# A change to a kernel

A Trainium2 kernel in Tile. Each change is traced through the code before it is run; then its result is given, and at the end why.

## The inputs

The reference program's inputs, by name, type and shape:

~~~text
x: float32 [16, 128, 256]
ctx_2048: float32 [16, 128, 256]
mask_BxS2_bk0: bool [16, 128]
L0_xattn_wq: float32 [256, 256]
L0_xattn_bq: float32 [256]
L0_xattn_wkv: float32 [512, 256]
L0_xattn_bkv: float32 [512]
L0_xattn_wp: float32 [256, 256]
L0_xattn_bp: float32 [256]
L0_ffn_attn_norm_w: float32 [256]
L0_ffn_q_w: float32 [2048, 256]
L0_ffn_k_w: float32 [512, 256]
L0_ffn_v_w: float32 [512, 256]
L0_ffn_o_w: float32 [256, 2048]
L0_ffn_q_norm_w: float32 [128]
L0_ffn_k_norm_w: float32 [128]
L0_ffn_ffn_norm_w: float32 [256]
L0_ffn_gate_w: float32 [8, 256]
L0_ffn_wg: float32 [8, 176, 256]
L0_ffn_wu: float32 [8, 176, 256]
L0_ffn_wd: float32 [8, 256, 176]
L1_ffn_w_gate: float32 [1024, 256]
L1_ffn_w_up: float32 [1024, 256]
L1_ffn_w_down: float32 [256, 1024]
L1_ffn_subln_weight: float32 [1024]
L2_xattn_q_w: float32 [256, 256]
L2_xattn_q_b: float32 [256]
L2_xattn_k_w: float32 [256, 256]
L2_xattn_k_b: float32 [256]
L2_xattn_v_w: float32 [256, 256]
L2_xattn_v_b: float32 [256]
L2_xattn_k_img_w: float32 [256, 256]
L2_xattn_k_img_b: float32 [256]
L2_xattn_v_img_w: float32 [256, 256]
L2_xattn_v_img_b: float32 [256]
L2_xattn_o_w: float32 [256, 256]
L2_xattn_o_b: float32 [256]
L2_xattn_norm_q_w: float32 [256]
L2_xattn_norm_k_w: float32 [256]
L2_xattn_norm_k_img_w: float32 [256]
L2_ffn_A: float32 [64, 16, 256]
L2_ffn_B: float32 [64, 256, 16]
L2_ffn_W: float32 [256, 256]
L2_ffn_bias: float32 [256]
L3_xattn_Wq: float32 [256, 256]
L3_xattn_bq: float32 [256]
L3_xattn_Wkv: float32 [256, 512]
L3_xattn_bkv: float32 [512]
L3_xattn_Wp: float32 [256, 256]
L3_xattn_bp: float32 [256]
L3_ffn_gate_w: float32 [8, 256]
L3_ffn_expert_gate: float32 [8, 176, 256]
L3_ffn_expert_up: float32 [8, 176, 256]
L3_ffn_expert_down: float32 [8, 256, 176]
L3_ffn_shared_gate: float32 [352, 256]
L3_ffn_shared_up: float32 [352, 256]
L3_ffn_shared_down: float32 [256, 352]
~~~

## The kernel

This version passes the check below. Parts that the changes do not touch are left out, as marked.

~~~python
from contextlib import contextmanager
import numpy as np
import concourse.bacc as bacc
import concourse.bass as bass
import concourse.tile as tile
from concourse import mybir
from concourse.bass_utils import run_bass_kernel_spmd
from concourse.masks import make_identity
F32 = mybir.dt.float32
BF16 = mybir.dt.bfloat16
F16 = mybir.dt.float16
I16 = mybir.dt.int16
U8 = mybir.dt.uint8
U32 = mybir.dt.uint32
AF = mybir.ActivationFunctionType
ALU = mybir.AluOpType
AX = mybir.AxisListType
PSUM = bass.MemoryType.PSUM
P = 128
NT = 16
D = 256
NH = 16
T = NT * P
MAGIC = 12582912.0
LN255 = 5.541263545158426
NEG = -1e30
class Net:
    def __init__(self, tc, pools, ins, out):
        self.tc, self.nc, self.i, self.out = tc, tc.nc, ins, out
        self.const, self.small = pools
        self.small0 = self.small
        self.ps = self.tag = None
        self.setup()
    def setup(self):
        nc, i = self.nc, self.i
        c = self.const
        self.ident = c.tile([P, P], F32, name="ident")
        make_identity(nc, self.ident)
        self.identb = c.tile([P, P], BF16, name="identb")
        nc.vector.tensor_copy(self.identb, self.ident)
        self.mhalf = c.tile([P, NH], F32, name="mhalf")
        nc.gpsimd.memset(self.mhalf, -0.5)
        self.unmagic = c.tile([P, 1], F32, name="unmagic")
        nc.gpsimd.memset(self.unmagic, -MAGIC)
        self.ones = c.tile([P, P], F32, name="ones")
        nc.gpsimd.memset(self.ones, 1.0)
        self.hmask = c.tile([P, 8], F32, name="hmask")
# ... lines 48 to 52 left out
        self.iota = c.tile([P, 64], F32, name="iota")
        nc.gpsimd.iota(self.iota, pattern=[[1, 64]], base=0, channel_multiplier=0,
                       allow_small_or_imprecise_dtypes=True)
        self.causal = c.tile([P, P], F32, name="causal")
# ... lines 57 to 59 left out
        self.x = [c.tile([P, D], F32, name=f"x{t}", tag=f"x{t}") for t in range(NT)]
        self.ctxT = c.tile([P, 2, T], F32, name="ctxT")
    def load_x(self):
        for t in range(NT):
            self.nc.sync.dma_start(self.x[t], self.i["x"][t])
            if t % 4 == 1:
                g = t // 4
                self.nc.sync.dma_start(
                    self.ctxT[:, :, g * 512:(g + 1) * 512],
                    self.i["ctxT"][:, g * 512:(g + 1) * 512].rearrange("(c p) t -> p c t", p=P))
    def load(self, name, shape, tag, pattern=None, dtype=F32, pool=None, src=None, **kw):
        t = (pool or self.w).tile(shape, dtype, name=f"w_{name}", tag=tag)
        a = self.i[name] if src is None else src
        self.nc.sync.dma_start(t, a.rearrange(pattern, **kw) if pattern else a)
        return t
    def rows(self, name, tag, cols=None):
        a = self.i[name]
        if cols is not None:
            a = a[cols]
        n = a.shape[0]
        t = self.w.tile([P, n], F32, name=f"r_{name}", tag=tag)
        self.nc.sync.dma_start(t, a.partition_broadcast(P))
        return t
    def cols(self, name, tag):
        n = self.i[name].shape[0] // P
        t = self.w.tile([P, n], F32, name=f"c_{name}", tag=tag)
        self.nc.sync.dma_start(t, self.i[name].rearrange("(c p) -> p c", p=P))
        return t
    @contextmanager
    def stream(self, name, bufs=2, small=3, tag=None):
        with (self.tc.tile_pool(name=name, bufs=bufs) as pool,
              self.tc.tile_pool(name=f"{name}_s", bufs=small) as sm):
            yield pool, sm, tag or name
    def side_by_side(self, starts):
        running, step = [], 0
        while running or any(k >= step for k in starts):
            running += [(st, make(self.enter(st))) for st, make in starts.get(step, ())]
            still = []
            for st, gen in running:
                self.enter(st)
                try:
                    next(gen)
                    still.append((st, gen))
                except StopIteration:
                    pass
            running, step = still, step + 1
    def run_all(self, gen):
        for _ in gen:
            pass
    def enter(self, stream):
        pool, self.small, self.tag = stream
        return pool
    def s(self, n=1, name="sm", dtype=F32):
        return self.small.tile([P, n], dtype, name=name, tag=f"{name}{n}")
    @contextmanager
    def psum(self, **bufs):
        with self.tc.tile_pool(name="psum", bufs=1, space=PSUM) as self.ps:
            self.bufs = bufs
            yield
            self.ps = None
    def bank(self, shape, tag, name, dtype=F32):
        return self.ps.tile(shape, dtype, name=name, tag=tag, bufs=self.bufs[tag])
    def mm(self, shape, name="mm", dtype=F32):
        return self.bank(shape, self.tag or "mm", name, dtype)
    def tp(self, shape, name="tp", dtype=F32):
        return self.bank(shape, self.tag or ("tp" if "tp" in self.bufs else "mm"), name, dtype)
    def sc(self, shape, name="sc", dtype=F32):
        return self.bank(shape, "sc", name, dtype)
    def rpow(self, out, in_, scale, eps):
        nc = self.nc
        n = out.shape[-1]
        v = self.s(n, "rp")
        nc.gpsimd.tensor_scalar(v, in_, scale, eps, ALU.mult, ALU.add)
        nc.gpsimd.tensor_tensor(out, v, self.mhalf[:, :n], ALU.pow)
    def layernorm(self, t, pool):
        nc = self.nc
        st = self.small.tile([P, 6], F32, name="ln_st", tag="ln_st")
        nc.vector.bn_stats(st, self.x[t])
        mv = self.small.tile([P, 2], F32, name="ln_mv", tag="ln_mv")
        nc.vector.bn_aggr(mv, st)
        r = self.s(1, "ln_r")
        self.rpow(r, mv[:, 1:2], 1.0, 1e-5)
        h = pool.tile([P, D], F32, name="ln_h", tag="ln_h")
        nc.vector.tensor_scalar(h, self.x[t], mv[:, 0:1], r, ALU.subtract, ALU.mult)
        return h
    def sumsq(self, in_, pool, n=D, junk=None):
        if junk is None:
            junk = pool.tile([P, n], F32, name="sq_junk", tag="sq_junk")
        ss = self.s(1, "ss")
        self.nc.scalar.activation(junk, in_, AF.Square, accum_out=ss)
        return ss
    def transposed(self, src, n, pool, name, scale=None, shift=None, dtype=F32, tag=None, bufs=None, act=False):
        nc = self.nc
        out = pool.tile([P, n, P], dtype, name=name, tag=tag or name, **({"bufs": bufs} if bufs else {}))
        for j0 in range(0, n, 4):
            m = min(4, n - j0)
            ps = self.tp([P, m, P])
            for j in range(m):
                nc.tensor.transpose(ps[:, j, :], src[:, (j0 + j) * P:(j0 + j + 1) * P], self.ident)
            if act and scale is not None:
                for j in range(m):
                    nc.scalar.activation(out[:, j0 + j, :], ps[:, j, :], AF.Identity,
                                         scale=scale[:, j0 + j:j0 + j + 1])
            elif act and shift is not None:
                nc.scalar.activation(out[:, j0:j0 + m, :], ps, AF.Identity, bias=self.unmagic)
            elif act:
                nc.scalar.copy(out[:, j0:j0 + m, :], ps)
            elif scale is not None:
                for j in range(m):
                    nc.vector.tensor_scalar(out[:, j0 + j, :], ps[:, j, :],
                                            scale[:, j0 + j:j0 + j + 1], None, ALU.mult)
            elif shift is not None:
                nc.vector.tensor_scalar(out[:, j0:j0 + m, :], ps, shift, None, ALU.add)
            elif (j0 // 4) % 2 == 0:
                nc.scalar.copy(out[:, j0:j0 + m, :], ps)
            else:
                nc.vector.tensor_copy(out[:, j0:j0 + m, :], ps)
        return out
    def matmul_acc(self, ps, pairs):
        n = len(pairs)
        for j, (a, b) in enumerate(pairs):
            self.nc.tensor.matmul(ps, a, b, start=(j == 0), stop=(j == n - 1))
    def quant(self, src, n, pool, name, floor=1e-8, act=False):
        nc = self.nc
        am = self.s(1, "am")
        nc.vector.tensor_reduce(am, src, AX.X, ALU.max, apply_absolute_value=True)
        sc = self.s(1, "qs")
        nc.vector.tensor_scalar(sc, am, 1.0 / 127.0, floor, ALU.mult, ALU.max)
        r = self.s(1, "qr")
        nc.vector.reciprocal(r, sc)
        v = pool.tile([P, n], F32, name="qv", tag=f"qv{n}")
        nc.vector.tensor_scalar(v, src, r, MAGIC, ALU.mult, ALU.add)
        return sc, self.transposed(v, n // P, pool, name, shift=-MAGIC, dtype=BF16, act=act)
    def attention(self, qT, kT, v, scale, pool, per_row=False):
        nc = self.nc
        av = self.bank([P, NH, 17], "av", "av")
        for g in range(4):
            oc, hs = g // 2, slice(4 * (g % 2), 4 * (g % 2) + 4)
            kx = pool.tile([P, 4, P], F32, name="kx", tag="kx", bufs=2)
            nc.gpsimd.tensor_tensor(kx, kT[oc].unsqueeze(1).to_broadcast([P, 4, P]),
                                    self.hmask[:, hs].unsqueeze(2).to_broadcast([P, 4, P]), ALU.mult)
            ps = self.mm([P, 4, P], "scores")
            nc.tensor.matmul(ps, qT[:, oc, :], kx, start=True, stop=True)
            mx = self.s(4, "mx")
            nc.vector.tensor_reduce(mx, ps, AX.X, ALU.max, negate=per_row)
            p = pool.tile([P, 4, P], F32, name="p", tag="p", bufs=2)
            if per_row:
                nc.vector.tensor_scalar(mx, mx, scale, None, ALU.mult)
                for h in range(4):
                    nc.scalar.activation(p[:, h, :], ps[:, h, :], AF.Exp, bias=mx[:, h:h + 1], scale=scale)
            else:
                nc.vector.tensor_tensor(p, ps, mx.unsqueeze(2).to_broadcast([P, 4, P]), ALU.subtract)
                nc.scalar.activation(p, p, AF.Exp, scale=scale)
            yield
            pT = self.transposed(p.rearrange("p h k -> p (h k)"), 4, pool, "pT", bufs=1 if per_row else 2)
            for h in range(4):
                nc.tensor.matmul(av[:, 4 * g + h, :], pT[:, h, :], v[:, 4 * g + h, :], start=True, stop=True)
        rz = self.s(NH, "rz")
        nc.vector.reciprocal(rz, av[:, :, 16])
        o = pool.tile([P, NH, 16], F32, name="o", tag="o")
        nc.vector.tensor_tensor(o, av[:, :, 0:16], rz.unsqueeze(2).to_broadcast([P, NH, 16]), ALU.mult)
        return o.rearrange("p h d -> p (h d)")
    def values(self, ps, bias, pool):
        v = pool.tile([P, NH, 17], F32, name="v", tag="v", bufs=2)
        self.nc.gpsimd.memset(v[:, :, 16:17], 1.0)
        self.nc.vector.tensor_tensor(v[:, :, 0:16], ps.rearrange("p (h d) -> p h d", d=16),
                                     bias.rearrange("p (h d) -> p h d", d=16), ALU.add)
        return v
    def quant_weight(self, name, pool, tag):
        nc = self.nc
        w = self.load(name, [P, 2, D], "x1", "(c p) i -> p c i", p=P)
        am = self.s(2, "wam")
        nc.vector.tensor_reduce(am, w, AX.X, ALU.max, apply_absolute_value=True)
        s = self.s(2, "ws")
        nc.vector.tensor_scalar(s, am, 1.0 / 127.0, 1e-8, ALU.mult, ALU.max)
        r = self.s(2, "wr")
        nc.vector.reciprocal(r, s)
        v = pool.tile([P, 2, D], F32, name="wv", tag="wv")
        wT = self.w.tile([P, 2, D], BF16, name=f"{name}T", tag=f"{tag}T")
        sb = self.w.tile([P, D], F32, name=f"{name}s", tag=f"{tag}s")
        bc = pool.tile([P, 2, P], F32, name="wbc", tag="wbc")
        ps = self.tp([P, 2, D], "wtp")
        pb = self.mm([P, D], "wsb")
        for oc in range(2):
            nc.vector.tensor_scalar(v[:, oc, :], w[:, oc, :], r[:, oc:oc + 1], MAGIC, ALU.mult, ALU.add)
            for ic in range(2):
                nc.tensor.transpose(ps[:, ic, oc * P:(oc + 1) * P], v[:, oc, ic * P:(ic + 1) * P], self.ident)
            nc.vector.tensor_scalar(bc[:, oc, :], self.ones, s[:, oc:oc + 1], None, ALU.mult)
            nc.tensor.matmul(pb[:, oc * P:(oc + 1) * P], bc[:, oc, :], self.ident, start=True, stop=True)
        nc.vector.tensor_scalar(wT, ps, -MAGIC, None, ALU.add)
        nc.vector.tensor_copy(sb, pb)
        return wT, sb
    def l0_xattn_weights(self):
        w = {}
        with self.tc.tile_pool(name="l0x_q", bufs=1) as pool:
            w["q"], w["sq"] = self.quant_weight("L0_xattn_wq", pool, "l0q")
            w["p"], w["sp"] = self.quant_weight("L0_xattn_wp", pool, "l0p")
        w["kv"] = self.load("L0_xattn_wkvT", [P, 2, 512], "x2", "(c p) o -> p c o", p=P)
        w["bq"], w["bp"] = self.rows("L0_xattn_bq", "b0"), self.rows("L0_xattn_bp", "b1")
        w["bv"] = self.rows("L0_xattn_bkv", "b2", slice(D, 2 * D))
        w["bk"] = self.cols("L0_xattn_bkv", "bc0")
        return w
    def l0_xattn(self, t, w, pool):
        nc = self.nc
        ctx = [self.ctxT[:, ic, t * P:(t + 1) * P] for ic in range(2)]
        ps = self.mm([P, 2, P], "kT")
        for oc in range(2):
            self.matmul_acc(ps[:, oc, :], [(w["kv"][:, ic, oc * P:(oc + 1) * P], ctx[ic]) for ic in range(2)])
        kT = pool.tile([P, 2, P], F32, name="kT", tag="kT", bufs=2)
        for oc in range(2):
            nc.scalar.activation(kT[:, oc, :], ps[:, oc, :], AF.Identity, bias=w["bk"][:, oc:oc + 1])
        ps = self.mm([P, D])
        self.matmul_acc(ps, [(ctx[ic], w["kv"][:, ic, D:]) for ic in range(2)])
        v = self.values(ps, w["bv"], pool)
        h = self.layernorm(t, pool)
        sx, hT = self.quant(h, D, pool, "hT")
        yield
        ps = self.mm([P, D])
        self.matmul_acc(ps, [(hT[:, ic, :], w["q"][:, ic, :]) for ic in range(2)])
        q = pool.tile([P, D], F32, name="q", tag="q")
        nc.vector.scalar_tensor_tensor(q, ps, sx, w["sq"], ALU.mult, ALU.mult)
        nc.gpsimd.tensor_tensor(q, q, w["bq"], ALU.add)
        qT = self.transposed(q, 2, pool, "qT")
        yield
        o = yield from self.attention(qT, [kT[:, oc, :] for oc in range(2)], v, 0.25, pool)
        so, oT = self.quant(o, D, pool, "oT")
        ps = self.mm([P, D])
        self.matmul_acc(ps, [(oT[:, ic, :], w["p"][:, ic, :]) for ic in range(2)])
        y = pool.tile([P, D], F32, name="y", tag="q")
        nc.vector.scalar_tensor_tensor(y, ps, so, w["sp"], ALU.mult, ALU.mult)
        nc.gpsimd.tensor_tensor(self.x[t], self.x[t], w["bp"], ALU.add)
        nc.gpsimd.tensor_tensor(self.x[t], self.x[t], y, ALU.add)
    def moe_weights(self, layer, ne):
        n, tail = divmod(ne * 176, P)
        wgu = self.load(f"{layer}_wgu", [P, 2, ne, 352], "mgu", "(c p) (e n) -> p c e n", p=P, n=352)
        wd = self.w.tile([P, n + (tail > 0), D], F32, name=f"w_{layer}_wd", tag="md")
        src = self.i[f"{layer}_wd"]
        self.nc.sync.dma_start(wd[:, :n, :], src[:n * P].rearrange("(c p) d -> p c d", p=P))
        if tail:
            self.nc.sync.dma_start(wd[:tail, n, :], src[n * P:])
        gate = self.load(f"{layer}_gateT", [P, 2, 8], "gate", "(c p) e -> p c e", p=P)
        return gate, wgu, wd
    def moe(self, hT, weights, ne, eps, pool, abufs=2):
        nc = self.nc
        gate, wgu, wd = weights
        inner = 176
        width = ne * inner
        ps = self.mm([P, 8], "logits")
        self.matmul_acc(ps, [(hT[:, ic, :], gate[:, ic, :]) for ic in range(2)])
        nm = self.s(1, "nm")
        nc.vector.tensor_reduce(nm, ps, AX.X, ALU.max, negate=True)
        p, z = self.s(8, "gp"), self.s(1, "gz")
        nc.scalar.activation(p, ps, AF.Exp, bias=nm, accum_out=z)
        rz = self.s(1, "grz")
        nc.vector.reciprocal(rz, z)
        nc.vector.tensor_scalar(p, p, rz, None, ALU.mult)
        top = self.s(8, "gtop")
        nc.vector.max(top, p)
        idx = self.s(8, "gidx", U32)
        nc.vector.max_index(idx, top, p)
        fidx = self.s(2, "gfidx")
        nc.vector.tensor_copy(fidx, idx[:, :2])
        den, w = self.s(1, "gden"), self.s(2, "gw")
        nc.vector.tensor_scalar(den, top[:, 0:1], top[:, 1:2], eps, ALU.add, ALU.add)
        nc.vector.reciprocal(den, den)
        nc.vector.tensor_scalar(w, top[:, :2], den, 0.5, ALU.mult, ALU.mult)
        comb, one = pool.tile([P, ne], F32, name="comb", tag="comb"), self.s(8, "gone")
        nc.vector.tensor_scalar(comb[:, :8], self.iota[:, :8], fidx[:, 0:1], w[:, 0:1], ALU.is_equal, ALU.mult)
        nc.vector.tensor_scalar(one, self.iota[:, :8], fidx[:, 1:2], w[:, 1:2], ALU.is_equal, ALU.mult)
        nc.vector.tensor_tensor(comb[:, :8], comb[:, :8], one, ALU.add)
        if ne > 8:
            nc.gpsimd.memset(comb[:, 8:], 0.5)
        n, tail = divmod(width, P)
        act = pool.tile([P, (n + (tail > 0)) * P], F32, name="act", tag="act", bufs=abufs)
        if tail:
            nc.gpsimd.memset(act[:, width:], 0.0)
        for e in range(ne):
            if e % 2 == 0:
                yield
            gu = self.mm([P, 2 * inner], "gu")
            self.matmul_acc(gu, [(hT[:, ic, :], wgu[:, ic, e, :]) for ic in range(2)])
            a = pool.tile([P, inner], F32, name="ma", tag="ma")
            nc.scalar.activation(a, gu[:, :inner], AF.Tanh, scale=0.5)
            nc.vector.scalar_tensor_tensor(a, a, 1.0, gu[:, :inner], ALU.add, ALU.mult)
            nc.vector.scalar_tensor_tensor(act[:, e * inner:(e + 1) * inner], a, comb[:, e:e + 1], gu[:, inner:],
                                           ALU.mult, ALU.mult)
        yield
        aT = self.transposed(act, n + (tail > 0), pool, "actT", bufs=abufs)
        out = self.mm([P, D], "moe")
        pairs = [(aT[:, c, :], wd[:, c, :]) for c in range(n)]
        if tail:
            pairs.append((aT[:tail, n, :], wd[:tail, n, :]))
        self.matmul_acc(out, pairs)
        return out
    def l0_ffn_weights(self, pool):
        nc, w = self.nc, {}
        w["q"] = self.load("L0_ffn_qT", [P, 2, 2048], "wa", "(c p) n -> p c n", p=P)
        w["kv"] = self.load("L0_ffn_kvT", [P, 2, 1024], "wc", "(c p) n -> p c n", p=P)
        w["o"] = self.load("L0_ffn_oT", [P, 16, D], "wb", "(c p) n -> p c n", p=P)
        w["an"], w["fn"] = self.cols("L0_ffn_attn_norm_w", "bc1"), self.cols("L0_ffn_ffn_norm_w", "bc2")
        qn, kn = self.rows("L0_ffn_q_norm_w", "b3"), self.rows("L0_ffn_k_norm_w", "b4")
        cs = self.load("rope", [P, 2, 64], "rope", pool=pool)
        ct, st = (pool.tile([P, 2, P], F32, name=n, tag=n) for n in ("ct", "st"))
        for j, n in enumerate((qn, kn)):
            for a in range(2):
                lo, hi = slice(64 * a, 64 * a + 64), slice(64 * (1 - a), 64 * (1 - a) + 64)
                nc.gpsimd.tensor_tensor(ct[:, j, lo], n[:, lo], cs[:, 0, :], ALU.mult)
                nc.gpsimd.tensor_tensor(st[:, j, lo], n[:, hi], cs[:, 1, :], ALU.mult)
        nc.gpsimd.tensor_scalar(st[:, :, :64], st[:, :, :64], -1.0, None, ALU.mult)
        w["ct"], w["st"] = ct, st
        w["moe"] = self.moe_weights("L0_ffn", 8)
        return w
    def rotated(self, ps, w, j, pool):
        nc = self.nc
        x = ps.rearrange("p (h d) -> p h d", d=P)
        rot = pool.tile([P, 4, P], F32, name="rot", tag="rot")
        nc.scalar.activation(rot, x, AF.Square)
        s, n = self.s(4, "s4"), self.s(4, "n4")
        nc.vector.tensor_reduce(s, rot, AX.X, ALU.add)
        self.rpow(n, s, 1.0 / P, 1e-6)
        r = pool.tile([P, 4, P], F32, name="r", tag="r")
        rot = pool.tile([P, 4, P], F32, name="rot", tag="rot")
        ct, st = (w[c][:, j, :].unsqueeze(1).to_broadcast([P, 4, P]) for c in ("ct", "st"))
        nc.vector.tensor_tensor(r, x, ct, ALU.mult)
        nc.vector.tensor_tensor(rot[:, :, :64], x[:, :, 64:], st[:, :, :64], ALU.mult)
        nc.vector.tensor_tensor(rot[:, :, 64:], x[:, :, :64], st[:, :, 64:], ALU.mult)
        nc.gpsimd.tensor_tensor(r, r, rot, ALU.add)
        return r, n
    def l0_keys(self, t, w, tiles, pool):
        nc = self.nc
        h = self.layernorm(t, pool)
        hn = pool.tile([P, D], F32, name="hn", tag="hn")
        ss, n = self.sumsq(h, pool, junk=hn), self.s(1, "n")
        self.rpow(n, ss, 1.0 / D, 1e-6)
        nc.vector.tensor_scalar(hn, h, n, None, ALU.mult)
        hT = self.transposed(hn, 2, pool, "hT", scale=w["an"])
        yield
        ps = self.bank([P, 512], "aq", "k")
        self.matmul_acc(ps, [(hT[:, c, :], w["kv"][:, c, :512]) for c in range(2)])
        r, n = self.rotated(ps, w, 1, pool)
        nc.gpsimd.tensor_tensor(r, r, n.unsqueeze(2).to_broadcast([P, 4, P]), ALU.mult)
        ps = self.bank([P, 512], "aq", "v")
        self.matmul_acc(ps, [(hT[:, c, :], w["kv"][:, c, 512:]) for c in range(2)])
        v = pool.tile([P, 512], F32, name="v", tag="v")
        nc.scalar.copy(v, ps)
        yield
        kT = self.transposed(r.rearrange("p h d -> p (h d)"), 4, pool, "kT")
        tiles[t] = h, hT, kT, v
    def l0_group(self, t, g, w, tiles, pool):
        nc = self.nc
        h, hT, kT, v = tiles[t]
        ps = self.bank([P, 512], "aq", "q")
        self.matmul_acc(ps, [(hT[:, c, :], w["q"][:, c, g * 512:(g + 1) * 512]) for c in range(2)])
        r, n = self.rotated(ps, w, 0, pool)
        qs, nb, z, rz = self.s(4, "qs"), self.s(4, "nb"), self.s(4, "z"), self.s(4, "rz")
        nc.gpsimd.tensor_scalar(qs, n, P ** -0.5, None, ALU.mult)
        qT = self.transposed(r.rearrange("p h d -> p (h d)"), 4, pool, "qT")
        yield
        ps = self.bank([P, 4, P], "as", "scores")
        for j in range(4):
            nc.tensor.matmul(ps[:, j, :], qT[:, j, :], kT[:, g, :], start=True, stop=True)
        s = pool.tile([P, 4, P], F32, name="s", tag="s")
        nc.vector.tensor_tensor(s, ps, self.causal.unsqueeze(1).to_broadcast([P, 4, P]), ALU.add)
        nc.vector.tensor_reduce(nb, s, AX.X, ALU.max, negate=True)
        nc.vector.tensor_tensor(nb, nb, qs, ALU.mult)
        for j in range(4):
            nc.scalar.activation(s[:, j, :], s[:, j, :], AF.Exp, bias=nb[:, j:j + 1],
                                 scale=qs[:, j:j + 1], accum_out=z[:, j:j + 1])
        nc.vector.reciprocal(rz, z)
        nc.gpsimd.tensor_tensor(s, s, rz.unsqueeze(2).to_broadcast([P, 4, P]), ALU.mult)
        yield
        pT = self.transposed(s.rearrange("p h k -> p (h k)"), 4, pool, "pT")
        ps = self.mm([P, 4, P], "oT")
        nc.tensor.matmul(ps, v[:, g * P:(g + 1) * P], pT, start=True, stop=True)
        oT = pool.tile([P, 4, P], F32, name="oT", tag="oT", bufs=1)
        nc.scalar.copy(oT, ps)
        if g == 0:
            tiles["proj"] = self.bank([P, D], "ap", "oproj")
        proj = tiles["proj"]
        for j in range(4):
            c = 4 * g + j
            nc.tensor.matmul(proj, oT[:, j, :], w["o"][:, c, :], start=(c == 0), stop=(c == 15))
        if g == 3:
            hid = tiles["hid", t] = pool.tile([P, D], F32, name="hid", tag="hid")
            nc.vector.tensor_tensor(hid, proj, h, ALU.add)
            nc.gpsimd.tensor_tensor(self.x[t], self.x[t], hid, ALU.add)
    def l0_moe(self, t, w, tiles, pool):
        nc = self.nc
        hid = tiles["hid", t]
        hn = pool.tile([P, D], F32, name="hn", tag="hn")
        ss, n = self.sumsq(hid, pool, junk=hn), self.s(1, "n")
        self.rpow(n, ss, 1.0 / D, 1e-6)
        nc.vector.tensor_scalar(hn, hid, n, None, ALU.mult)
        hT = self.transposed(hn, 2, pool, "hT", scale=w["fn"])
        out = yield from self.moe(hT, w["moe"], 8, 1e-9, pool, 1)
        nc.vector.tensor_tensor(self.x[t], out, self.x[t], ALU.add)
    @contextmanager
    def l0_weights(self, pool):
        self.tag = "x"
        yield self.l0_xattn_weights(), self.l0_ffn_weights(pool)
    def l0(self):
        with self.tc.tile_pool(name="l0w", bufs=1) as wp, self.psum(x=1, av=1, aq=1, a=1, **{"as": 1}, ap=1, m=2), self.l0_weights(wp) as (wx, wf), (
                self.stream("x", bufs=1, small=2)) as sx, self.stream("a") as sa, self.stream("m", small=2) as sm:
            tiles = {}
            starts = {}
            for t in range(NT):
                starts.setdefault(4 * t, []).append((sx, lambda p, t=t: self.l0_xattn(t, wx, p)))
                starts.setdefault(4 * t + 8, []).append((sa, lambda p, t=t: self.l0_keys(t, wf, tiles, p)))
                for g in range(4):
                    starts.setdefault(4 * t + 11 + g, []).append(
                        (sa, lambda p, t=t, g=g: self.l0_group(t, g, wf, tiles, p)))
                starts.setdefault(4 * t + 17, []).append((sm, lambda p, t=t: self.l0_moe(t, wf, tiles, p)))
            self.side_by_side(starts)
        self.tag, self.small = None, self.small0
    def l1_xattn(self, t, pool):
        nc = self.nc
        ctx = pool.tile([P, D], F32, name="ctx", tag="ctx", bufs=2)
        nc.sync.dma_start(ctx, self.i["ctx"][t])
        mask = pool.tile([P, P], U8, name="mask", tag="mask", bufs=2)
        nc.sync.dma_start(mask, self.i["mask"][t].partition_broadcast(P))
        m, neg = (pool.tile([P, P], F32, name=n, tag=n) for n in ("m", "neg"))
        nc.gpsimd.tensor_copy(m, mask)
        nc.gpsimd.tensor_scalar(neg, m, -1.0, -NEG, ALU.add, ALU.mult)
        valid = self.s(1, "valid")
        nc.vector.tensor_reduce(valid, m, AX.X, ALU.max)
        h = self.layernorm(t, pool)
        hT = self.transposed(h, 2, pool, "hT")
        yield
        ps = self.mm([P, P], "scores")
        self.matmul_acc(ps, [(hT[:, c, :], self.ctxT[:, c, t * P:(t + 1) * P]) for c in range(2)])
        s = pool.tile([P, P], F32, name="s", tag="s")
        nc.vector.scalar_tensor_tensor(s, ps, D ** -0.5, neg, ALU.mult, ALU.add)
        nm, z, rz = self.s(1, "nm"), self.s(1, "z"), self.s(1, "rz")
        nc.vector.tensor_reduce(nm, s, AX.X, ALU.max, negate=True)
        nc.scalar.activation(s, s, AF.Exp, bias=nm, accum_out=z)
        nc.vector.reciprocal(rz, z)
        nc.vector.tensor_tensor(rz, rz, valid, ALU.mult)
        yield
        pT = self.transposed(s, 1, pool, "pT")
        ps = self.mm([P, D], "read")
        nc.tensor.matmul(ps, pT[:, 0, :], ctx, start=True, stop=True)
        nc.vector.scalar_tensor_tensor(self.x[t], ps, rz, self.x[t], ALU.mult, ALU.add)
    W1 = 1024
    def l1_ffn_weights(self):
        nc, W = self.nc, self.W1
        w = {"subln": self.rows("L1_ffn_subln_weight", "subln")}
        with self.tc.tile_pool(name="l1r", bufs=1) as pool:
            raw = [self.load("L1_ffn_gateT", [P, 2, W], "ra", "(c p) n -> p c n", p=P, pool=pool),
                   self.load("L1_ffn_upT", [P, 2, W], "rb", "(c p) n -> p c n", p=P, pool=pool),
                   self.load("L1_ffn_downT", [P, 8, D], "rc", "(c p) n -> p c n", p=P, pool=pool)]
            sums = self.s(3, "wsum")
            for j, r in enumerate(raw):
                nc.vector.tensor_reduce(sums[:, j:j + 1], r, AX.XY, ALU.add, apply_absolute_value=True)
            ps = self.mm([P, 3], "wtot")
            nc.tensor.matmul(ps, self.ones, sums, start=True, stop=True)
            mean = w["mean"] = self.w.tile([P, 3], F32, name="wmean", tag="wmean")
            nc.vector.tensor_scalar(mean, ps, 1.0 / (W * D), 1e-5, ALU.mult, ALU.max)
            r = self.s(3, "wr")
            nc.vector.reciprocal(r, mean)
            for j, (n, v) in enumerate(zip(("gate", "up", "down"), raw)):
                eng = nc.gpsimd if j == 1 else nc.vector
                w[n] = self.w.tile(list(v.shape), BF16, name=f"tern{j}", tag=f"tern{j}")
                eng.tensor_scalar(v, v, r[:, j:j + 1], 1.0, ALU.mult, ALU.min)
                eng.tensor_scalar(v, v, -1.0, MAGIC, ALU.max, ALU.add)
                nc.scalar.activation(w[n], v, AF.Identity, bias=self.unmagic)
        return w
    def l1_ffn(self, t, w, pool):
        nc, W, mean = self.nc, self.W1, w["mean"]
        h = self.layernorm(t, pool)
        sx, hT = self.quant(h, D, pool, "hT", 1e-5 / 127.0, act=True)
        cg, cu = self.s(1, "cg"), self.s(1, "cu")
        nc.vector.tensor_scalar(cg, sx, mean[:, 0:1], None, ALU.mult)
        nc.vector.tensor_scalar(cu, sx, mean[:, 1:2], None, ALU.mult)
        yield
        a = pool.tile([P, W], F32, name="a", tag="a")
        ss = self.s(2, "ss")
        for j, n in enumerate(range(0, W, 512)):
            gate, up = self.bank([P, 512], "w", "gate"), self.bank([P, 512], "w", "up")
            for ps, m in ((gate, w["gate"]), (up, w["up"])):
                self.matmul_acc(ps, [(hT[:, c, :], m[:, c, n:n + 512]) for c in range(2)])
            r = pool.tile([P, 512], F32, name="relu", tag="relu")
            nc.scalar.activation(r, gate, AF.Relu, scale=cg)
            nc.scalar.activation(r, r, AF.Square)
            nc.vector.scalar_tensor_tensor(a[:, n:n + 512], up, cu, r, ALU.mult, ALU.mult)
            junk = pool.tile([P, 512], BF16, name="junk", tag="junk")
            nc.scalar.activation(junk, a[:, n:n + 512], AF.Square, accum_out=ss[:, j:j + 1])
            nc.gpsimd.tensor_tensor(a[:, n:n + 512], a[:, n:n + 512], w["subln"][:, n:n + 512], ALU.mult)
        yield
        sm, n = self.s(1, "sm"), self.s(1, "n")
        nc.vector.tensor_reduce(sm, ss, AX.X, ALU.add)
# ... lines 550 to 557 left out
        nc.vector.tensor_scalar(a, a, r, MAGIC, ALU.mult, ALU.add)
        yield
        aT = self.transposed(a, 8, pool, "aT", shift=-MAGIC, dtype=BF16, act=True)
        ps = self.mm([P, D], "down")
        self.matmul_acc(ps, [(aT[:, c, :], w["down"][:, c, :]) for c in range(8)])
        nc.vector.scalar_tensor_tensor(self.x[t], ps, cd, self.x[t], ALU.mult, ALU.add)
    def l2_xattn_weights(self):
        w = {n: self.load(f"L2_xattn_{n}T", [P, 2, k * D], f"x2{n}", "(c p) n -> p c n", p=P)
             for n, k in (("q", 1), ("kv", 2), ("o", 1))}
        for n, b in (("qb", "q"), ("kb", "k_img"), ("vb", "v_img"), ("ob", "o")):
            w[n] = self.rows(f"L2_xattn_{b}_b", f"x2{n}")
        w["qn"], w["kn"] = self.cols("L2_xattn_norm_q_w", "x2qn"), self.cols("L2_xattn_norm_k_img_w", "x2kn")
        return w
    def l2_xattn(self, t, w, pool):
        nc = self.nc
# ... lines 573 to 575 left out
        k = pool.tile([P, D], F32, name="k", tag="k")
# ... lines 577 to 580 left out
        h = self.layernorm(t, pool)
        yield
        hT = self.transposed(h, 2, pool, "hT")
        ps = self.mm([P, D], "q")
        self.matmul_acc(ps, [(hT[:, c, :], w["q"][:, c, :]) for c in range(2)])
        q = pool.tile([P, D], F32, name="q", tag="q")
# ... lines 587 to 590 left out
        nc.gpsimd.tensor_scalar(qs, qs, 0.25, None, ALU.mult)
        yield
        qT = self.transposed(q, 2, pool, "qT", scale=w["qn"], act=True)
        o = yield from self.attention(qT, [kT[:, c, :] for c in range(2)], v, qs, pool, True)
        oT = self.transposed(o, 2, pool, "oT")
        ps = self.mm([P, D], "out")
# ... lines 597 to 600 left out
    def l2_ffn_weights(self):
        return {"a": self.load("L2_ffn_AT", [P, 2, self.A2 * self.R2], "f2a", "(c p) n -> p c n", p=P),
                "b": self.load("L2_ffn_B", [P, 8, D], "f2b", "(c p) n -> p c n", p=P),
                "w": self.load("L2_ffn_WT", [P, 2, D], "f2w", "(c p) n -> p c n", p=P),
                "bias": self.rows("L2_ffn_bias", "f2bias")}
    def l2_ffn(self, t, w, pool):
        nc = self.nc
        A, R, K, H = self.A2, self.R2, 4, 32
# ... lines 609 to 611 left out
        nc.gpsimd.tensor_tensor(self.x[t], self.x[t], w["bias"], ALU.add)
        yield
        ss = self.s(A, "ss")
        vecs = []
        for j, a in enumerate(halves):
# ... lines 617 to 620 left out
            sq = pool.tile([P, H, R], F32, name="sq", tag="sq", bufs=2)
# ... lines 622 to 629 left out
        for k in range(1, K):
            nc.vector.scalar_tensor_tensor(routes, self.iota, fidx[:, k:k + 1], routes, ALU.is_equal, ALU.add)
        yield
        rb = routes.unsqueeze(2).to_broadcast([P, A, R])
        z = pool.tile([P, A, R], F32, name="z", tag="z")
# ... lines 635 to 639 left out
        nc.gpsimd.tensor_tensor(z, rb, v.unsqueeze(1).to_broadcast([P, A, R]), ALU.mult)
        yield
        zT = self.transposed(z.rearrange("p a r -> p (a r)"), 8, pool, "zT", act=True)
        ps = self.mm([P, D], "out")
# ... lines 644 to 646 left out
    def quant_heads(self, src, pool):
        nc = self.nc
        v = src.rearrange("p (h d) -> p h d", d=16)
        am, sc, r = self.s(NH, "ham"), self.s(NH, "hs"), self.s(NH, "hr")
        nc.vector.tensor_reduce(am, v, AX.X, ALU.max, apply_absolute_value=True)
        nc.vector.tensor_scalar(sc, am, 1.0 / 127.0, 1e-8, ALU.mult, ALU.max)
        nc.vector.reciprocal(r, sc)
        nc.gpsimd.tensor_tensor(v, v, r.unsqueeze(2).to_broadcast([P, NH, 16]), ALU.mult)
        nc.gpsimd.tensor_scalar(src, src, MAGIC, None, ALU.add)
        return v, sc
    def transposed_heads(self, src, out):
        ps = self.tp([P, 8, P], "htp", BF16)
        for j in range(8):
            self.nc.tensor.transpose(ps[:, j, :], src[:, 2 * j:2 * j + 2, :].rearrange("p h d -> p (h d)"), self.identb)
        self.nc.scalar.copy(out, ps)
    def l3_weights(self):
        w = {n: self.load(f"L3_xattn_{k}", [P, 2, D], f"x3{n}", "(c p) n -> p c n", p=P)
             for n, k in (("q", "Wq"), ("o", "Wp"))}
        w["qb"], w["ob"] = self.rows("L3_xattn_bq", "x3qb"), self.rows("L3_xattn_bp", "x3ob")
        w["k"] = [self.w.tile([P, 8, T // 2], BF16, name=f"kst{j}", tag=f"kst{j}") for j in range(2)]
        w["v"] = self.w.tile([P, NT, D], BF16, name="v_int", tag="v_int")
        w["sv"] = self.w.tile([P, 2], F32, name="sv", tag="sv")
        return w
    def l3_kv_weights(self):
        return {"kv": self.load("L3_xattn_Wkv", [P, 2, 2 * D], "x3kv", "(c p) n -> p c n", p=P),
                "kb": self.rows("L3_xattn_bkv", "x3kb", slice(0, D)), "vb": self.cols("L3_xattn_bkv", "x3vb")}
    def l3_keys(self, t, w, w3, pool):
# ... lines 674 to 676 left out
        k = pool.tile([P, D], F32, name="k", tag="k")
        nc.vector.tensor_tensor(k, ps, w["kb"], ALU.add)
        kh, sk = self.quant_heads(k, pool)
        nc.gpsimd.tensor_scalar(k, k, -MAGIC, None, ALU.add)
        yield
        nc.gpsimd.tensor_tensor(kh, kh, sk.unsqueeze(2).to_broadcast([P, NH, 16]), ALU.mult)
        parts = pool.tile([P, NH, 64], BF16, name="parts", tag="parts")
        nc.gpsimd.memset(parts[:, :, 48:], 0.0)
        for j in range(3):
            nc.vector.tensor_copy(parts[:, :, 16 * j:16 * j + 16], kh)
            if j < 2:
                nc.vector.tensor_tensor(kh, kh, parts[:, :, 16 * j:16 * j + 16], ALU.subtract)
        yield
        a, b = divmod(t * P, T // 2)
        self.transposed_heads(parts, w3["k"][a][:, :, b:b + P])
    def l3_values(self, w, w3, pool):
        nc = self.nc
        am, r, am1 = self.s(8, "vam"), self.s(2, "vr"), self.s(2, "vam1")
        def piece(oc, n):
            ps = self.mm([P, 512], "vT")
            self.matmul_acc(ps, [(w["kv"][:, c, D + oc * P:D + (oc + 1) * P], self.ctxT[:, c, n:n + 512])
                                 for c in range(2)])
            vT = pool.tile([P, 512], F32, name="vT", tag="vT")
            nc.scalar.activation(vT, ps, AF.Identity, bias=w["vb"][:, 2 + oc:3 + oc])
            return vT
        for j in range(8):
            vT = piece(j // 4, 512 * (j % 4))
            nc.vector.tensor_reduce(am[:, j:j + 1], vT, AX.X, ALU.max, apply_absolute_value=True)
            yield
        nc.vector.tensor_reduce(am1, am.rearrange("p (o n) -> p o n", o=2), AX.X, ALU.max)
        nc.vector.tensor_scalar(w3["sv"], am1, 1.0 / 127.0, 1e-8, ALU.mult, ALU.max)
        nc.vector.reciprocal(r, w3["sv"])
        for j in range(8):
# ... lines 710 to 712 left out
            vi = pool.tile([P, 4, P], BF16, name="vi", tag="vi")
            nc.gpsimd.tensor_scalar(vi.rearrange("p j t -> p (j t)"), vT, -MAGIC, None, ALU.add)
            yield
            ps = self.tp([P, 4, P], "vtp", BF16)
            for i in range(4):
                nc.tensor.transpose(ps[:, i, :], vi[:, i, :], self.identb)
            nc.scalar.copy(w3["v"][:, t:t + 4, oc * P:(oc + 1) * P], ps)
    def middle(self, w3):
        with (self.tc.tile_pool(name="w1", bufs=1) as self.w, self.psum(e=1, w=3, x=2, av=1, f=1)):
# ... lines 722 to 738 left out
    def l3_xattn(self, w3):
        nc, tc = self.nc, self.tc
        qw, ow, qb, ob, kst, v, sv = (w3[n] for n in ("q", "o", "qb", "ob", "k", "v", "sv"))
        LAG = 4
        E = mybir.EngineType
        with (tc.tile_pool(name="l3x", bufs=2) as pool, tc.tile_pool(name="l3p", bufs=3) as pp,
              tc.tile_pool(name="l3t", bufs=LAG + 1) as tp):
            st = {}
            def norm(t):
                s = self.small.tile([P, 6], F32, name="ln_st", tag="ln_st")
                nc.vector.bn_stats(s, self.x[t])
                mv = self.small.tile([P, 2], F32, name="ln_mv", tag="ln_mv")
                nc.vector.bn_aggr(mv, s)
                r = self.s(1, "ln_r")
                self.rpow(r, mv[:, 1:2], 1.0, 1e-5)
                st["mv"], st["r"] = mv, r
            def norm_apply(t):
                st["h"] = pool.tile([P, D], F32, name="ln_h", tag="ln_h")
                nc.vector.tensor_scalar(st["h"], self.x[t], st["mv"][:, 0:1], st["r"], ALU.subtract, ALU.mult)
            def turn_h(t):
                st["hT"] = self.transposed(st["h"], 2, pool, "hT")
            def project_q(t):
                st["q"] = self.mm([P, D], "q")
                self.matmul_acc(st["q"], [(st["hT"][:, c, :], qw[:, c, :]) for c in range(2)])
            def bias_q(t):
                q = pool.tile([P, D], F32, name="q", tag="q")
# ... lines 765 to 774 left out
                qi = pool.tile([P, NH, 64], BF16, name="qi", tag="qi")
# ... lines 776 to 779 left out
            def turn_q(t):
                st["qT", t] = pool.tile([P, 8, P], BF16, name="qT", tag="qT")
                self.transposed_heads(st["qi"], st["qT", t])
            def divide(t):
                rz, z = self.s(NH, "rz"), st.pop(("z", t))
                nc.vector.tensor_reduce(rz, z, AX.X, ALU.add)
                nc.vector.reciprocal(rz, rz)
                nc.vector.tensor_scalar(rz, rz, 2.0 ** 24, None, ALU.mult)
                st["o"] = pool.tile([P, NH, 16], F32, name="o", tag="o")
                nc.vector.tensor_tensor(st["o"], st.pop(("av", t)), rz.unsqueeze(2).to_broadcast([P, NH, 16]), ALU.mult)
                nc.gpsimd.tensor_tensor(self.x[t], self.x[t], ob, ALU.add)
            def turn_o(t):
                ps = st["oTp"] = self.mm([P, 2, P], "oTp")
                o = st["o"].rearrange("p h d -> p (h d)")
                for c in range(2):
                    nc.tensor.transpose(ps[:, c, :], o[:, c * P:(c + 1) * P], self.ident)
            def scale_o(t):
                st["oT"] = pool.tile([P, 2, P], F32, name="oT", tag="oT")
                for c in range(2):
                    nc.vector.tensor_scalar(st["oT"][:, c, :], st["oTp"][:, c, :], sv[:, c:c + 1], None, ALU.mult)
            def project_o(t):
                st["out"] = self.mm([P, D], "out")
                self.matmul_acc(st["out"], [(st["oT"][:, c, :], ow[:, c, :]) for c in range(2)])
            def residual(t):
                nc.vector.tensor_tensor(self.x[t], st["out"], self.x[t], ALU.add)
            def scores(u, q):
                t, hd = divmod(u, NH)
                j, rows = hd // 2, slice(64 * (hd % 2), 64 * (hd % 2) + 64)
                ps = st["s", u, q] = self.bank([P, 512], "piece", "piece")
                nc.tensor.matmul(ps, st["qT", t][rows, j, :], kst[q // 2][rows, j, 512 * (q % 2):512 * (q % 2) + 512],
                                 start=True, stop=True)
            def peak(u, q):
                if q == 0:
                    st["nm", u] = self.s(4, "nm")
                nc.vector.tensor_reduce(st["nm", u][:, q:q + 1], st["s", u, q], AX.X, ALU.max, negate=True)
            def exponentials(u):
                t, hd = divmod(u, NH)
                if hd == 0:
                    st["z", t] = pool.tile([P, NH, 4], F32, name="z", tag="z")
# ... lines 819 to 821 left out
                p = pp.tile([P, T], I16, name="p", tag="p")
# ... lines 823 to 825 left out
                pT = st["pT", u] = tp.tile([P, NT, P], I16, name="pT", tag="pT")
                nc.sync.dma_start_transpose(pT, p)
            def values(u):
                t, hd = divmod(u, NH)
                if hd == 0:
                    st["av", t] = self.bank([P, NH, 16], "av", "av")
                pb = st.pop(("pT", u)).bitcast(F16)
                for c in range(NT):
                    nc.tensor.matmul(st["av", t][:, hd, :], pb[:, c, :], v[:, c, hd * 16:(hd + 1) * 16],
                                     start=(c == 0), stop=(c == NT - 1))
            next_tile = {0: norm, 1: norm_apply, 2: turn_h, 3: project_q, 4: bias_q, 10: turn_q}
            last_tile = {LAG: divide, LAG + 1: turn_o, LAG + 2: scale_o, LAG + 3: project_o, LAG + 4: residual}
            N = NT * NH
            with tc.manual_schedule(engines={E.PE, E.DVE, E.Activation, E.Pool, E.SP}):
# ... lines 840 to 845 left out
                for u in range(N + NH):
# ... lines 847 to 854 left out
                    if u + 1 < N:
                        for q in range(2):
                            scores(u + 1, q)
                    if t + 1 < NT and hd in next_tile:
                        next_tile[hd](t + 1)
                    if t > 0 and hd in last_tile:
                        last_tile[hd](t - 1)
                    if u + 1 < N:
                        for q in range(2):
                            peak(u + 1, q)
    def l3_ffn(self):
        moe_w = self.moe_weights("L3_ffn", 10)
        with self.psum(m=8), self.stream("m") as st:
            pool = self.enter(st)
            def tile(t):
                h = self.layernorm(t, pool)
                hT = self.transposed(h, 2, pool, "hT")
                out = yield from self.moe(hT, moe_w, 10, 1e-20, pool)
                self.nc.vector.tensor_tensor(self.x[t], out, self.x[t], ALU.add)
                self.nc.sync.dma_start(self.out[t], self.x[t])
            self.side_by_side({5 * t: [(st, lambda p, t=t: tile(t))] for t in range(NT)})
        self.tag, self.small = None, self.small0
    def run(self):
        self.load_x()
        with self.tc.tile_pool(name="w0", bufs=1) as self.w:
            self.l0()
        with self.tc.tile_pool(name="w3", bufs=1) as self.w:
            w3 = self.l3_weights()
            self.middle(w3)
            with self.psum(mm=1, av=1, piece=6):
                self.l3_xattn(w3)
        with self.tc.tile_pool(name="w4", bufs=1) as self.w:
            self.l3_ffn()
def build(tc, ins, out):
    with (
        tc.tile_pool(name="const", bufs=1) as const,
        tc.tile_pool(name="small", bufs=3) as small,
    ):
        Net(tc, (const, small), ins, out).run()
def layouts(a):
# ... lines 895 to 929 left out
    d["L3_ffn_wd"] = np.concatenate([f["L3_ffn_expert_down"].transpose(0, 2, 1).reshape(-1, D),
                                     f["L3_ffn_shared_down"].T], axis=0)
    return {k: np.ascontiguousarray(v) for k, v in d.items()}
def kernel(**inputs):
    arrays = layouts(inputs)
    nc = bacc.Bacc("TRN2", target_bir_lowering=False, num_devices=1)
    ins = {
        k: nc.dram_tensor(f"in_{k}", a.shape, mybir.dt.from_np(a.dtype), kind="ExternalInput").ap()
        for k, a in arrays.items()
    }
    out = nc.dram_tensor("out", (NT, P, D), F32, kind="ExternalOutput").ap()
    with tile.TileContext(nc) as tc:
        build(tc, ins, out)
    r = run_bass_kernel_spmd(nc, [{f"in_{k}": a for k, a in arrays.items()}], core_ids=[0])
    return r.results[0]["out"]
~~~

## The check

Each version is built for the chip and then run in the instruction-level simulator with its race detector on. The run must end, and the outputs must be finite and agree with the reference within bounds. A version can fail by a data race, a semaphore race, a deadlock, NaN or inf, wrong values, a read of memory that it has not written, or a refusal by the build. The simulator fills memory that was never written with NaN and refuses most reads of bytes that still belong to an earlier tile. Tile gives a tile its slot at its first write; tiles of one tag take their slots in the order in which the code first writes them, while other ready work may be reordered; a deadlock over slots is found when the kernel is built.

## Change 1, to the kernel above

~~~diff
--- before.py
+++ after.py
@@ -193,7 +193,7 @@
     def attention(self, qT, kT, v, scale, pool, per_row=False):
         nc = self.nc
         av = self.bank([P, NH, 17], "av", "av")
-        for g in range(4):
+        def group(g):
             oc, hs = g // 2, slice(4 * (g % 2), 4 * (g % 2) + 4)
             kx = pool.tile([P, 4, P], F32, name="kx", tag="kx", bufs=2)
             nc.gpsimd.tensor_tensor(kx, kT[oc].unsqueeze(1).to_broadcast([P, 4, P]),
@@ -210,10 +210,18 @@
             else:
                 nc.vector.tensor_tensor(p, ps, mx.unsqueeze(2).to_broadcast([P, 4, P]), ALU.subtract)
                 nc.scalar.activation(p, p, AF.Exp, scale=scale)
+            return p
+        p = group(0)
+        for g in range(4):
             yield
-            pT = self.transposed(p.rearrange("p h k -> p (h k)"), 4, pool, "pT", bufs=1 if per_row else 2)
+            last = p
+            if per_row and g < 3:
+                p = group(g + 1)
+            pT = self.transposed(last.rearrange("p h k -> p (h k)"), 4, pool, "pT", bufs=1 if per_row else 2)
             for h in range(4):
                 nc.tensor.matmul(av[:, 4 * g + h, :], pT[:, h, :], v[:, 4 * g + h, :], start=True, stop=True)
+            if not per_row and g < 3:
+                p = group(g + 1)
         rz = self.s(NH, "rz")
         nc.vector.reciprocal(rz, av[:, :, 16])
         o = pool.tile([P, NH, 16], F32, name="o", tag="o")
@@ -279,8 +287,8 @@
         q = pool.tile([P, D], F32, name="q", tag="q")
         nc.vector.scalar_tensor_tensor(q, ps, sx, w["sq"], ALU.mult, ALU.mult)
         nc.gpsimd.tensor_tensor(q, q, w["bq"], ALU.add)
+        yield
         qT = self.transposed(q, 2, pool, "qT")
-        yield
         o = yield from self.attention(qT, [kT[:, oc, :] for oc in range(2)], v, 0.25, pool)
         so, oT = self.quant(o, D, pool, "oT")
         ps = self.mm([P, D])
@@ -413,8 +421,8 @@
         r, n = self.rotated(ps, w, 0, pool)
         qs, nb, z, rz = self.s(4, "qs"), self.s(4, "nb"), self.s(4, "z"), self.s(4, "rz")
         nc.gpsimd.tensor_scalar(qs, n, P ** -0.5, None, ALU.mult)
+        yield
         qT = self.transposed(r.rearrange("p h d -> p (h d)"), 4, pool, "qT")
-        yield
         ps = self.bank([P, 4, P], "as", "scores")
         for j in range(4):
             nc.tensor.matmul(ps[:, j, :], qT[:, j, :], kT[:, g, :], start=True, stop=True)
~~~

### Trace

1. Hunks in order.
   - `attention`, first hunk: the loop body up to the exponentials becomes a plain inner function `group(g)`. It touches tags `kx`, `p` (bufs=2), `mx4` and the stream's PSUM tag.
   - `attention`, second hunk: `group(0)` is run first. `group(g + 1)` then comes before the transposes if `per_row`, otherwise after the `av` matmuls.
   - `l0_xattn`: `yield` moves from after `qT = self.transposed(q, ...)` to before it. This touches SBUF tags `q` and `qT` and PSUM tag `x`.
   - `l0_group`: the same move around its `qT`. This touches SBUF tags `r` and `qT`, PSUM tags `a` and `as`.

2. `group` holds no `yield`, so it is an ordinary call that runs when invoked and returns `p`. Of its free names, `qT`, `kT`, `pool`, `scale`, `per_row` are arguments of `attention`, and `nc` is set at its start. For `per_row=False` the order is group(0), yield, pT0, av0, group(1), yield, ..., pT3, av3. The old loop gave that same order, with four yields. The first two hunks leave `l0_xattn`'s attention unchanged.

3. For `per_row=True`: is `p` with two slots enough? Trip g=0: `last`=p0 and group(1) writes p1, two live; then p0's transposes finish with it. Trip g=1: group(2) writes p2 into p0's slot, whose readers were issued in trip 0. Trip g=2: p3 takes p1's slot the same way. Trip g=3 calls no group. `kx` is read only by its own scores matmul. The scores bank is released by that group's exponentials before the transposes request theirs, so one bank would also do. Closed by `last = p` and `g < 3`. The streams of `middle` are left out.

4. `l0_group`: `r` is now read one step later. Stream `a` has bufs=2 by default. With t fixed, group g writes `r` at step 4t+11+g and reads it at 4t+12+g. Keys of t+1 start at 4t+12, write `r` at 4t+13 and read it at 4t+14. At 4t+13 the running order is group 0, group 1 (frees its `r`), keys (writes one), then group 2 (writes one): two live. At 4t+14 keys and group 2 both free theirs before group 3 writes. The `aq` bank is consumed inside `rotated` in the same segment. This fits.

5. `l0_xattn` segments after the change, by local step:
   - 0: through `hT`.
   - 1: `q` is written, with the bias added, then `yield`.
   - 2: the `qT` transposes and group(0).
   - 3, 4, 5: pT/av 0 to 2, with groups 1 to 3.
   - 6: pT3, `o`, `oT`, the projection and `y`.

   Tile t starts at step 4t, so t=0 reaches local 6 at step 6. Tile t=1 starts at step 4, writes its `q` at step 5 and transposes it at step 6.

6. The stream is `self.stream("x", bufs=1, small=2)`, so each tag of its main pool `x` without its own `bufs` has one slot. `y` is `pool.tile([P, D], F32, name="y", tag="q")`: it shares the single slot of `q`. Question: can y of tile 0 be written while q of tile 1 is live?

   `running` keeps older generators first, so at step 6 tile 0 is traced before tile 1. Code order for tag `q` is q0 (step 1), q1 (step 5), y0 (step 6). y0's first write, `nc.vector.scalar_tensor_tensor(y, ps, so, w["sp"], ...)`, must wait for q1's release. q1's last readers are tile 1's transposes, traced later in step 6. Before the change those transposes were in step 5, ahead of y0.

7. Could the scheduler bring q1's transposes ahead of y0? They write `ps = self.tp([P, m, P])`, which uses tag `x` because `self.tag` is `x`. `self.psum(x=1, ...)` gives that tag one bank. Code order of tag `x` at step 6 is tile 0's pT, its oT, its projection `ps`, then tile 1's q transposes. The projection bank is held until y0's instruction reads it. The transposes need that bank and come after it in the tag's first-write order.

8. The cycle is therefore: y0 needs the `q` slot held by q1; q1 needs its transposes; those need the `x` bank held by tile 0's projection; that bank is freed only by y0. Reordering other ready work cannot break it. It arises at t=0/1 and at every later pair.

9. Other tags under the move: `qT` (one slot) of tile 1 is written at step 6, and tile 0's last reader is group(3) at step 5, so it is free. `kT` and `v` have bufs=2, as their lifetimes need. No race or unwritten read appears there.

10. Forecast: `attention` and `l0_group` hold up. The moved `yield` in `l0_xattn` closes a two-resource cycle between the one-slot tag `q` and the one-bank tag `x`, certain on every schedule and met at build time, when slots are assigned. The version should fail by deadlock before any value is computed.

Verdict before the run: it deadlocks (chance of passing: 3 in 100).

### Result

The version deadlocked.

~~~text
DeadlockException: Deadlock detected!
Tile kx_490 (needed by I-491, InstTensorTensor from kernel.py::199) is waiting for a slot of tag 'kx' (without tag= or offset=, a tile's tag is its name) of pool 'x' (bufs=2); all of that tag's slots are held by kx_450, kx_470.
Tile v_807 (needed by I-808, InstMemset from kernel.py::232) is waiting for a slot of tag 'v' (without tag= or offset=, a tile's tag is its name) of pool 'x' (bufs=2); all of that tag's slots are held by v_357, v_534.
Tile tp_445 (needed by I-446, InstMatmult from kernel.py::158) is waiting for a slot of tag 'x' of pool 'psum' (bufs=1); all of that tag's slots are held by mm_437.
Tile y_440 (needed by I-441, InstTensorScalarPtr from kernel.py::297) is waiting for a slot of tag 'q' of pool 'x' (bufs=1); all of that tag's slots are held by q_406.
Tile ln_h_1265 (needed by I-1266, InstTensorScalarPtr from kernel.py::143) is waiting for a slot of tag 'ln_h' (without tag= or offset=, a tile's tag is its name) of pool 'x' (bufs=1); all of that tag's slots are held by ln_h_818.
Tile ln_mv_2366 (needed by I-2367, InstBNStatsAggregate from kernel.py::139) is waiting for a slot of tag 'ln_mv' (without tag= or offset=, a tile's tag is its name) of pool 'x_s' (bufs=2); all of that tag's slots are held by ln_mv_1259, ln_mv_1790.
Tile ln_st_3516 (needed by I-3517, InstBNStats from kernel.py::137) is waiting for a slot of tag 'ln_st' (without tag= or offset=, a tile's tag is its name) of pool 'x_s' (bufs=2); all of that tag's slots are held by ln_st_2364, ln_st_2940.
If the tiles on a line above must be live at the same time, raise bufs= for their tag or give some of them another tag.
  line 949, in kernel: with tile.TileContext(nc) as tc:
~~~

## Trying a fix

Steps 6 to 8 of the trace found this. y_440 (kernel.py::297) waits for tag 'q', held by q_406; tp_445 (kernel.py::158), its transposes' bank, waits for tag 'x', held by mm_437, the projection. The repair keeps the moved yield and puts y in the slot of the finished o.

~~~diff
--- before.py
+++ after.py
@@ -294,5 +294,5 @@
         ps = self.mm([P, D])
         self.matmul_acc(ps, [(oT[:, ic, :], w["p"][:, ic, :]) for ic in range(2)])
-        y = pool.tile([P, D], F32, name="y", tag="q")
+        y = pool.tile([P, D], F32, name="y", tag="o")
         nc.vector.scalar_tensor_tensor(y, ps, so, w["sp"], ALU.mult, ALU.mult)
         nc.gpsimd.tensor_tensor(self.x[t], self.x[t], w["bp"], ALU.add)
~~~

The last readers of o are the reduction and scaling inside quant, both traced before y, and the next tile writes its o four steps later. So y can drain the projection bank while the next q stays live. Both tiles take 1024 bytes per partition, so no space is added. The one-slot qT is free by then, and the av bank is taken a step later. The left-out segments of middle, where attention also changed, remain the main risk. Chance of passing: 90 in 100.

The patched version passed the check.

The pass confirms that the shared slot of `o` ends the deadlock, and the outputs agree with the reference; the patched version was not run on a chip. The patch cures the fault and keeps every hunk of the change. It gives up a little freedom: the next tile's `o` must wait for the last read of `y`. No other printed place needs the same mend. No run tested the `attention` or `l0_group` hunks alone.

## Why change 1 failed

The deciding rule is given under "The check": tiles of one tag are first written in the order in which the code writes them. A later tile therefore cannot pass an earlier one, even when only the later one could free what the earlier one's reader needs. Before the change the transposes stood ahead of the `yield`, so `q` was finished with a whole step before the older tile wrote `y`.

On a chip. The build stops while the instructions are being ordered, so no program exists and nothing reaches a chip.

The trace in hindsight. The forecast before the run was right, and by the real cause. Steps 5 to 8 decided it, and they hold: the segment table, the shared tag, the single bank and the cycle. The two-slot count for `r` in step 4 also recounts.

Step 3 left the streams of `middle` open, since their lines are left out. The patched version passed with the `attention` and `l0_group` hunks in place, so within this check those doubts did not come true, though no run tried either hunk by itself.

To carry over. When a `yield` is moved between a tile's write and its last read, list every tile sharing that tag, and check which of them the code, in any generator, now first writes between that write and that read. If the tiles live at once are then more than the tag's slots, check whether the read needs, directly or through other waits, a slot or a result that comes only after the blocked write.
